# A change to a kernel

A Trainium2 kernel in Tile. Each change is traced through the code before it is run; then its result is given, and at the end why.

## The inputs

From the reference program:

~~~python
kernel_name = 'mk_adj_preln_d2_adj_256_8f8e17'
def setup_inputs(seed: int = 0):
    np.random.seed(seed)
    _w = jnp.asarray
    def _rec_inputs():
        import jax
        import jax.numpy as jnp
        _gk = jax.random.key(seed)
        x = -0.0005207 + 1.001 * jax.random.normal(jax.random.fold_in(_gk, 1), (8, 2048, 256), jnp.float32)
        _w = (1.0 + jnp.arange(2048, dtype=jnp.float32)) ** -0.5
        _w = _w / _w.mean()
        _pij = jnp.clip(0.0078125 * _w[:, None] * _w[None, :], 0.0, 1.0)
        _a = jax.random.uniform(jax.random.fold_in(_gk, 2), (2048, 2048)) < _pij
        adj = _a.astype(jnp.int32)
        return x, adj
    x, adj = _rec_inputs()
    def _L0_gnn_setup():
        import jax, jax.numpy as jnp
        import numpy as np
        import math
        CHUNK = 256
        NUM_HEADS = 4
        EPS = 1e-05
        key = jax.random.key(seed)
        ks = jax.random.split(key, 12)
        B, N, F = (4, 2048, 256)
        x = jax.random.normal(ks[0], (B, N, F), dtype=jnp.float32)
        adj_matrix = jax.random.randint(ks[1], (N, N), 0, 2, dtype=jnp.int32)
        s = 1.0 / math.sqrt(F)
        Wq = jax.random.normal(ks[2], (F, F), dtype=jnp.float32) * s
        bq = jnp.zeros((F,), dtype=jnp.float32)
        Wk = jax.random.normal(ks[3], (F, F), dtype=jnp.float32) * s
        bk = jnp.zeros((F,), dtype=jnp.float32)
        Wv = jax.random.normal(ks[4], (F, F), dtype=jnp.float32) * s
        bv = jnp.zeros((F,), dtype=jnp.float32)
        Wo = jax.random.normal(ks[5], (F, F), dtype=jnp.float32) * s
        bo = jnp.zeros((F,), dtype=jnp.float32)
        gamma = jnp.ones((F,), dtype=jnp.float32)
        beta = jnp.zeros((F,), dtype=jnp.float32)
        return {'x': x, 'adj_matrix': adj_matrix, 'Wq': Wq, 'bq': bq, 'Wk': Wk, 'bk': bk, 'Wv': Wv, 'bv': bv, 'Wo': Wo, 'bo': bo, 'gamma': gamma, 'beta': beta}
    _L0_gnn_all = _L0_gnn_setup()
    _L0_gnn_in = {k: v for k, v in _L0_gnn_all.items() if k in ('Wq', 'bq', 'Wk', 'bk', 'Wv', 'bv', 'Wo', 'bo', 'gamma', 'beta', )}
    del _L0_gnn_all
    def _L1_gnn_setup():
        import jax, jax.numpy as jnp
        import numpy as np
        IN_F = 256
        OUT_F = 256
        ALPHA = 0.01
        NEG_INF = -1000000000.0
        key = jax.random.key(seed)
        k_inp, k_adj, k_W, k_a = jax.random.split(key, 4)
        inp = jax.random.normal(k_inp, (8, 2048, IN_F), dtype=jnp.float32)
        adj = jax.random.randint(k_adj, (2048, 2048), 0, 2, dtype=jnp.int32)
        gain = 1.414
        lim_W = gain * np.sqrt(6.0 / (IN_F + OUT_F))
        W = jax.random.uniform(k_W, (IN_F, OUT_F), minval=-lim_W, maxval=lim_W, dtype=jnp.float32)
        lim_a = gain * np.sqrt(6.0 / (2 * OUT_F + 1))
        a = jax.random.uniform(k_a, (2 * OUT_F, 1), minval=-lim_a, maxval=lim_a, dtype=jnp.float32)
        return {'inp': inp, 'adj': adj, 'W': W, 'a': a}
    _L1_gnn_all = _L1_gnn_setup()
    _L1_gnn_in = {k: v for k, v in _L1_gnn_all.items() if k in ('W', 'a', )}
    del _L1_gnn_all
    return {
        "x": x,
        "adj": adj,
        "L0_gnn_Wq": _L0_gnn_in["Wq"],
        "L0_gnn_bq": _L0_gnn_in["bq"],
        "L0_gnn_Wk": _L0_gnn_in["Wk"],
        "L0_gnn_bk": _L0_gnn_in["bk"],
        "L0_gnn_Wv": _L0_gnn_in["Wv"],
        "L0_gnn_bv": _L0_gnn_in["bv"],
        "L0_gnn_Wo": _L0_gnn_in["Wo"],
        "L0_gnn_bo": _L0_gnn_in["bo"],
        "L0_gnn_gamma": _L0_gnn_in["gamma"],
        "L0_gnn_beta": _L0_gnn_in["beta"],
        "L1_gnn_W": _L1_gnn_in["W"],
        "L1_gnn_a": _L1_gnn_in["a"],
    }
~~~

## The kernel

This version passes the check below.

~~~python
from contextlib import ExitStack
import concourse.bass as bass
import concourse.tile as tile
from concourse import mybir
from concourse.masks import make_identity
from concourse._compat import with_exitstack
F32 = mybir.dt.float32
BF16 = mybir.dt.bfloat16
I32 = mybir.dt.int32
I8 = mybir.dt.int8
AF = mybir.ActivationFunctionType
ALU = mybir.AluOpType
AX = mybir.AxisListType
PSUM = bass.MemoryType.PSUM
P = 128
EPS = 1e-5
HEADS = 4
CHUNK = 256
CLIP = 10.0
SLOPE = 0.01
SHIFT = 30.0
@with_exitstack
def gnn_two_layers(
    ctx: ExitStack,
    tc: tile.TileContext,
    x: bass.AP,
    adj: bass.AP,
    wq: bass.AP,
    bq: bass.AP,
    wk: bass.AP,
    bk: bass.AP,
    wv: bass.AP,
    bv: bass.AP,
    wo: bass.AP,
    bo: bass.AP,
    gamma: bass.AP,
    beta: bass.AP,
    w1: bass.AP,
    a1: bass.AP,
    out: bass.AP,
):
    nc = tc.nc
    B, N, F = x.shape
    FC = F // P
    DH = F // HEADS
    NP = HEADS // 2
    NT = N // P
    NB = 512
    TB = NB // P
    NNB = N // NB
    NCH = N // CHUNK
    KT = CHUNK // P
    SC = float(DH) ** 0.5
    assert F == 256 and DH == 64 and N % NB == 0 and KT == 2
    const = ctx.enter_context(tc.tile_pool(name="const", bufs=1))
    xpool = ctx.enter_context(tc.tile_pool(name="xpool", bufs=2))
    small = ctx.enter_context(tc.tile_pool(name="small", bufs=4))
    ps = ctx.enter_context(tc.tile_pool(name="ps", bufs=2, space=PSUM))
    def ps_s():
        return ps.tile([P, 2, 512], F32, tag="s", name="ps_s")
    def ps_m():
        return ps.tile([P, 512], F32, tag="m", name="ps_m", bufs=4)
    nc.scalar.preload_act_table_set("natural_log_exp_and_others")
    work = ctx.enter_context(tc.tile_pool(name="work", bufs=2, reuse_waits="tile"))
    ident = const.tile([P, P], F32, name="ident")
    make_identity(nc, ident)
    ident_b = const.tile([P, P], BF16, name="ident_b")
    nc.vector.tensor_copy(ident_b, ident)
    neghalf = const.tile([P, TB], F32, name="neghalf")
    nc.gpsimd.memset(neghalf, -0.5)
    negshift = const.tile([P, 1], F32, name="negshift")
    nc.gpsimd.memset(negshift, -SHIFT)
    ones = const.tile([P, DH], F32, name="ones")
    nc.gpsimd.memset(ones, 1.0)
    wqT = const.tile([P, FC, F], F32, name="wqT")
    wkT = const.tile([P, FC, F], F32, name="wkT")
    wvT = const.tile([P, FC, F], F32, name="wvT")
    woT = const.tile([P, FC, F], F32, name="woT")
    w1s = const.tile([P, FC, F + 2], F32, name="w1s")
    bounds = [const.tile([P, NT, NB], I8, name=f"bound{nb}") for nb in range(NNB)]
    lone = const.tile([P, NT], F32, name="lone")
    missing = const.tile([P, NT, 2], F32, name="missing")
    g = const.tile([P, NT, F + 1], F32, name="g")
    nc.gpsimd.memset(g[:, :, F:F + 1], 1.0)
    def row(src):
        return bass.AP(tensor=src.tensor, offset=src.offset, ap=[[0, P], [1, F]])
    def row_bcast(src, name):
        t = const.tile([P, F], F32, name=name)
        nc.sync.dma_start(t, row(src))
        return t
    def column(src, name):
        t = const.tile([P, FC], F32, name=name)
        nc.sync.dma_start(t, src.rearrange("(c p) -> p c", p=P))
        return t
    def load_x(b, nb, tag, bufs):
        t = xpool.tile([P, TB, F], F32, tag=tag, name=tag, bufs=bufs)
        nc.sync.dma_start(t, x[b, nb * NB:(nb + 1) * NB, :].rearrange("(t p) f -> p t f", p=P))
        return t
    def hn_tile(name="hn"):
        return work.tile([P, 2, F], F32, tag="hn", name=name, bufs=5)
    def first(piece):
        piece.first = True
        return piece
    def load_weight(w):
        raw = hn_tile("raw")
        nc.sync.dma_start(raw, w.rearrange("(c p) f -> p c f", p=P))
        return raw
    def turn_weight(raw, wT):
        pt = ps_m()
        for di in range(FC):
            for do in range(FC):
                k = di * FC + do
                nc.tensor.transpose(pt[:, k * P:(k + 1) * P], raw[:, do, di * P:(di + 1) * P], ident)
        nc.vector.tensor_copy(wT.rearrange("p c f -> p (c f)"), pt)
    HALF = N // 2
    def load_rows(t, half):
        rows = xpool.tile([P, HALF], I32, tag="x", name="rows", bufs=NNB)
        nc.sync.dma_start(rows, adj[t * P:(t + 1) * P, half * HALF:(half + 1) * HALF])
        return rows
    def missing_of(rows, t, half):
        z = work.tile([P, HALF], BF16, tag="hn", name="z", bufs=5)
        nc.vector.tensor_scalar(
            z, rows, 0.0, 0.0, op0=ALU.is_equal, op1=ALU.add, accum_out=missing[:, t, half:half + 1]
        )
        return z
    def turn_missing(z):
        pt = ps.tile([P, 8, P], BF16, tag="m", name="ps_z", bufs=4)
        for k in range(8):
            nc.tensor.transpose(pt[:, k, :], z[:, k * P:(k + 1) * P], ident_b)
        return pt
    def keep_bounds(pt, t, half):
        nc.scalar.activation(
            bounds[t // TB][:, half * 8:(half + 1) * 8, (t % TB) * P:(t % TB + 1) * P], pt, AF.Copy,
            scale=-2.0 * CLIP * SC, bias=CLIP * SC,
        )
    def find_lone():
        nc.vector.tensor_reduce(lone, missing, AX.X, ALU.add)
        nc.vector.tensor_scalar(lone, lone, float(N), None, op0=ALU.is_equal)
    def adjacency(t0):
        got = {}
        parts = [(t0 + i, half) for i in range(TB) for half in range(2)]
        def load(i):
            got[i] = load_rows(*parts[i])
        def find(i):
            got[i] = missing_of(got[i], *parts[i])
        def turn(i):
            got[i] = turn_missing(got[i])
        def keep(i):
            keep_bounds(got.pop(i), *parts[i])
        todo = {}
        for i in range(len(parts)):
            for at, piece in ((2 * i - 4, load), (2 * i, find), (2 * i, turn)):
                todo.setdefault(at, []).append(lambda piece=piece, i=i: piece(i))
            todo.setdefault(2 * i + 1, []).append(first(lambda i=i: keep(i)))
        return todo
    def norm_stats(t4, mv, tiles):
        for t in tiles:
            stats = small.tile([P, 6], F32, tag="stats", name="stats")
            nc.vector.bn_stats(stats, t4[:, t, :])
            nc.vector.bn_aggr(mv[:, t, :], stats)
    def norm_power(mv, rn):
        ve = small.tile([P, TB], F32, tag="ve", name="ve", bufs=2)
        nc.vector.tensor_scalar_add(ve, mv[:, :, 1], EPS)
        nc.gpsimd.tensor_tensor(rn[:, 0, :], ve, neghalf, op=ALU.pow)
    def norm_shift(mv, rn):
        nc.vector.scalar_tensor_tensor(
            rn[:, 1, :], mv[:, :, 0], -1.0, rn[:, 0, :], op0=ALU.mult, op1=ALU.mult
        )
    def norm_tiles(tag, bufs):
        mv = small.tile([P, TB, 2], F32, tag="mv", name="mv")
        rn = small.tile([P, 2, TB], F32, tag=tag, name=tag, bufs=bufs)
        return mv, rn
    def normed(t4, rn, t2):
        hn = hn_tile()
        for i in range(2):
            t = 2 * t2 + i
            nc.scalar.activation(
                hn[:, i, :], t4[:, t, :], AF.Relu, bias=rn[:, 1, t:t + 1], scale=rn[:, 0, t:t + 1]
            )
        return hn
    def transposed(hns, c):
        pt = ps_m()
        for t in range(TB):
            nc.tensor.transpose(pt[:, t * P:(t + 1) * P], hns[t // 2][:, t % 2, c * P:(c + 1) * P], ident)
        return pt
    class Projection:
        def __init__(self, b):
            self.b = b
            self.q = self.k = self.v = None
            self.x, self.mv, self.rn, self.hns, self.hT = {}, {}, {}, {}, {}
        def load(self, nb):
            self.x[nb] = load_x(self.b, nb, "xp", 2)
        def stats(self, nb, tiles):
            if tiles[0] == 0:
                self.mv[nb], self.rn[nb] = norm_tiles("krn", 2 * NNB)
            norm_stats(self.x[nb], self.mv[nb], tiles)
            if tiles[-1] == TB - 1:
                norm_power(self.mv[nb], self.rn[nb])
        def shift(self, nb):
            norm_shift(self.mv[nb], self.rn[nb])
        def norm(self, nb, t2):
            self.hns.setdefault(nb, []).append(normed(self.x[nb], self.rn[nb], t2))
        def turn(self, nb, c):
            if c == 0:
                self.hT[nb] = work.tile([P, FC, NB], F32, tag="hT", name="hT")
            pt = transposed(self.hns[nb], c)
            if c == 0:
                nc.vector.tensor_copy(self.hT[nb][:, 0, :], pt)
            else:
                nc.scalar.activation(self.hT[nb][:, 1, :], pt, AF.Copy)
        def tiles(self):
            self.q = [work.tile([P, N], F32, tag=f"q{i}", name=f"q{i}", bufs=1) for i in range(NP)]
            self.k = [work.tile([P, N], F32, tag=f"k{i}", name=f"k{i}", bufs=1) for i in range(NP)]
        def qk(self, nb):
            cols = slice(nb * NB, (nb + 1) * NB)
            for w, b_c, dst in ((wqT, bq_c, self.q), (wkT, bk_c, self.k)):
                for do in range(FC):
                    pp = ps_m()
                    for di in range(FC):
                        nc.tensor.matmul(
                            pp, w[:, di, do * P:(do + 1) * P], self.hT[nb][:, di, :],
                            start=di == 0, stop=di == FC - 1,
                        )
                    nc.scalar.activation(dst[do][:, cols], pp, AF.Identity, bias=b_c[:, do:do + 1])
        def values(self, nb):
            if self.v is None:
                self.v = work.tile([P, NT, F], F32, tag="v", name="v", bufs=1)
            for t2 in range(TB // 2):
                pp = ps_m()
                for i in range(2):
                    t = 2 * t2 + i
                    for di in range(FC):
                        nc.tensor.matmul(
                            pp[:, i * F:(i + 1) * F], self.hT[nb][:, di, t * P:(t + 1) * P], wvT[:, di, :],
                            start=di == 0, stop=di == FC - 1,
                        )
                t0 = nb * TB + 2 * t2
                nc.vector.tensor_tensor(
                    self.v[:, t0:t0 + 2, :], pp.rearrange("p (i f) -> p i f", i=2),
                    bv_r[:, None, :].to_broadcast([P, 2, F]), op=ALU.add,
                )
    class Attention:
        STEPS = [(nb, p, j) for nb in range(NNB) for p in range(NP) for j in range(NCH)]
        def __init__(self, proj):
            self.q, self.k, self.v = proj.q, proj.k, proj.v
            self.es, self.both, self.num, self.rz, self.ctxT = {}, {}, {}, {}, {}
        def front(self, n):
            nb, p, j = self.STEPS[n]
            ss = []
            for kt in range(KT):
                mt = j * KT + kt
                s = ps_s()
                for i in range(2):
                    nc.tensor.matmul(
                        s[:, i, :], self.k[p][i * DH:(i + 1) * DH, mt * P:(mt + 1) * P],
                        self.q[p][i * DH:(i + 1) * DH, nb * NB:(nb + 1) * NB], start=True, stop=True,
                    )
                ss.append(s)
            es = self.es[n] = []
            for kt in range(KT):
                mt = j * KT + kt
                e = work.tile([P, 2, NB], F32, tag="e", name="e", bufs=6)
                nc.vector.scalar_tensor_tensor(
                    e, ss[kt], -CLIP * SC, bounds[nb][:, mt, :][:, None, :].to_broadcast([P, 2, NB]),
                    op0=ALU.max, op1=ALU.min,
                )
                nc.scalar.activation(e, e, AF.Exp, scale=1.0 / SC)
                es.append(e)
            both = self.both[n] = work.tile([P, 2, NB], F32, tag="both", name="both")
            nc.gpsimd.tensor_tensor(both, es[0], es[1], op=ALU.add)
        def back(self, n):
            nb, p, j = self.STEPS[n]
            es, both = self.es.pop(n), self.both.pop(n)
            num = self.num[n] = ps_m()
            for kt in range(KT):
                for i in range(2):
                    h = 2 * p + i
                    nc.tensor.matmul(
                        num[i * DH:(i + 1) * DH, :], self.v[:, j * KT + kt, h * DH:(h + 1) * DH],
                        es[kt][:, i, :], start=kt == 0, stop=kt == KT - 1,
                    )
            total = ps_m()
            for i in range(2):
                nc.tensor.matmul(total[i * DH:(i + 1) * DH, :], ones, both[:, i, :], start=True, stop=True)
            rz = self.rz[n] = work.tile([P, NB], F32, tag="rz", name="rz", bufs=3)
            nc.scalar.activation(rz, total, AF.Ln)
            nc.scalar.activation(rz, rz, AF.Exp, scale=-1.0)
        def close(self, n):
            nb, p, j = self.STEPS[n]
            num, rz = self.num.pop(n), self.rz.pop(n)
            if (p, j) == (0, 0):
                self.ctxT[nb] = work.tile([P, NP, NB], F32, tag="ctx", name="ctxT")
            dst = self.ctxT[nb][:, p, :]
            if j == 0:
                nc.vector.tensor_tensor(dst, num, rz, op=ALU.mult)
            else:
                nc.vector.tensor_tensor(rz, num, rz, op=ALU.mult)
                nc.gpsimd.tensor_tensor(dst, dst, rz, op=ALU.add)
    class Between:
        def __init__(self, nb, proj, attention, sd, sums):
            self.nb, self.proj, self.attention, self.sd, self.sums = nb, proj, attention, sd, sums
            self.hn0, self.pp, self.hns = {}, {}, []
        def load(self):
            self.x4 = load_x(self.proj.b, self.nb, "x", NNB)
        def residual(self, t2):
            self.hn0[t2] = normed(self.x4, self.proj.rn[self.nb], t2)
        def output(self, t2):
            ctxT = self.attention.ctxT[self.nb]
            pp = self.pp[t2] = ps_m()
            for i in range(2):
                t = 2 * t2 + i
                for c in range(FC):
                    nc.tensor.matmul(
                        pp[:, i * F:(i + 1) * F], ctxT[:, c, t * P:(t + 1) * P], woT[:, c, :],
                        start=c == 0, stop=c == FC - 1,
                    )
        def take(self, t2):
            if t2 == 0:
                self.o4 = work.tile([P, TB, F], F32, tag="o4", name="o4", bufs=1)
                self.mv, self.rn = norm_tiles("rn", 4)
            nc.vector.tensor_tensor(
                self.o4[:, 2 * t2:2 * t2 + 2, :], self.pp[t2].rearrange("p (i f) -> p i f", i=2),
                self.hn0[t2], op=ALU.add,
            )
        def bias(self):
            nc.vector.tensor_tensor(
                self.o4, self.o4, bo_r[:, None, :].to_broadcast([P, TB, F]), op=ALU.add
            )
        def stats(self, tiles):
            norm_stats(self.o4, self.mv, tiles)
            if tiles[-1] == TB - 1:
                norm_power(self.mv, self.rn)
        def shift(self):
            norm_shift(self.mv, self.rn)
        def scaled(self):
            for t in range(TB):
                o = self.o4[:, t, :]
                nc.scalar.activation(
                    o, o, AF.Identity, bias=self.rn[:, 1, t:t + 1], scale=self.rn[:, 0, t:t + 1]
                )
        def gamma(self):
            nc.vector.tensor_tensor(
                self.o4, self.o4, gamma_r[:, None, :].to_broadcast([P, TB, F]), op=ALU.mult
            )
        def beta(self):
            nc.vector.tensor_tensor(
                self.o4, self.o4, beta_r[:, None, :].to_broadcast([P, TB, F]), op=ALU.add
            )
        def add(self):
            nc.gpsimd.tensor_tensor(self.x4, self.x4, self.o4, op=ALU.add)
        def stats1(self, tiles):
            if tiles[0] == 0:
                self.mv1, self.rn1 = norm_tiles("rn", 4)
            norm_stats(self.x4, self.mv1, tiles)
            if tiles[-1] == TB - 1:
                norm_power(self.mv1, self.rn1)
        def shift1(self):
            norm_shift(self.mv1, self.rn1)
        def norm1(self, t2):
            self.hns.append(normed(self.x4, self.rn1, t2))
        def turn1(self, c):
            self.pt = transposed(self.hns, c)
        def keep1(self, c):
            if c == 0:
                self.hT = work.tile([P, FC, NB], F32, tag="hT", name="hT")
            nc.scalar.activation(
                self.hT[:, c, :], self.pt, AF.Copy, accum_out=self.sums[:, self.nb, c:c + 1]
            )
        def values(self, t):
            pp = self.pp[t] = ps_m()
            for di in range(FC):
                nc.tensor.matmul(
                    pp[:, 0:F + 2], self.hT[:, di, t * P:(t + 1) * P], w1s[:, di, :],
                    start=di == 0, stop=di == FC - 1,
                )
        def keep(self, t):
            pp = self.pp[t]
            at = self.nb * TB + t
            nc.scalar.activation(g[:, at, 0:F], pp[:, 0:F], AF.Copy)
            nc.vector.tensor_copy(self.sd[:, :, at], pp[:, F:F + 2])
        def beside(self):
            return {
                0: [self.load],
                2: [lambda: self.residual(0), lambda: self.output(0)],
                3: [lambda: self.take(0), lambda: self.residual(1), lambda: self.output(1)],
                4: [lambda: self.take(1)],
                5: [self.bias],
                6: [lambda: self.stats(range(0, 2))],
                7: [lambda: self.stats(range(2, 4))],
                8: [self.shift, self.scaled],
                9: [self.gamma],
                10: [self.beta, self.add],
                11: [lambda: self.stats1(range(0, 2))],
                12: [lambda: self.stats1(range(2, 4))],
                13: [self.shift1, lambda: self.norm1(0), lambda: self.norm1(1)],
                14: [lambda: self.turn1(0)],
                15: [lambda: self.keep1(0), lambda: self.turn1(1)],
                16: [lambda: self.keep1(1), lambda: self.values(0)],
                17: [lambda: self.keep(0), lambda: self.values(1)],
                18: [lambda: self.keep(1), lambda: self.values(2)],
                19: [lambda: self.keep(2), lambda: self.values(3)],
                20: [lambda: self.keep(3)],
            }
    class Layer1:
        def __init__(self, b, xs, sd, sums):
            self.b, self.xs, self.sd, self.sums = b, xs, sd, sums
            self.src = {}
        def mean(self):
            hsum = small.tile([P, FC], F32, tag="hsum", name="hsum", bufs=1)
            nc.vector.tensor_reduce(hsum, self.sums.rearrange("p n c -> p c n"), AX.X, ALU.add)
            pm = ps_m()[:, 0:F]
            for c in range(FC):
                nc.tensor.matmul(
                    pm, hsum[:, c:c + 1].to_broadcast([P, P]), w1s[:, c, 0:F], start=c == 0, stop=c == FC - 1
                )
            self.average = work.tile([P, F], F32, tag="mean", name="mean", bufs=1)
            nc.scalar.activation(self.average, pm, AF.Relu, scale=1.0 / N)
        def targets(self):
            self.cd = small.tile([P, 2, NT], F32, tag="cd", name="cd", bufs=2)
            nc.scalar.activation(self.cd[:, 0, :], self.sd[:, 1, :], AF.Exp)
            nc.scalar.activation(self.cd[:, 1, :], self.sd[:, 1, :], AF.Exp, scale=SLOPE, bias=negshift)
        def sources(self, nb):
            pt = ps_m() if nb < 2 or nb % 2 else ps_s()[:, 0, :]
            for i in range(TB):
                t = TB * nb + i
                nc.tensor.transpose(
                    pt[:, i * P:(i + 1) * P], self.sd[:, 0, t:t + 1].to_broadcast([P, P]), ident
                )
            self.src[nb] = work.tile([P, NB], F32, tag="hn", name="src", bufs=5)
            nc.scalar.activation(self.src[nb], pt, AF.Exp, scale=1.0 - SLOPE, bias=negshift)
        def weights(self, nb, j2):
            w = work.tile([P, 2, NB], F32, tag="e", name="w", bufs=6)
            for i in range(2):
                j = 2 * j2 + i
                nc.vector.tensor_scalar(
                    w[:, i, :], self.src[nb], self.cd[:, 0, j:j + 1], self.cd[:, 1, j:j + 1],
                    op0=ALU.mult, op1=ALU.max,
                )
            nc.vector.scalar_tensor_tensor(
                w, bounds[nb][:, 2 * j2:2 * j2 + 2, :], 0.0, w, op0=ALU.is_gt, op1=ALU.mult
            )
            return w
        def accumulators(self, nb):
            if nb % 2 == 0:
                return [a[:, i, :] for a in (ps_s(), ps_s()) for i in range(2)]
            return [ps_m() for _ in range(TB)]
        def products(self, accs, w, j2):
            for i in range(2):
                j = 2 * j2 + i
                for t in range(TB):
                    nc.tensor.matmul(
                        accs[t][:, 0:F + 1], w[:, i, t * P:(t + 1) * P], g[:, j, :],
                        start=j == 0, stop=j == NT - 1,
                    )
        def finish(self, nb, accs):
            x4 = self.xs[nb]
            for t in range(TB):
                acc = accs[t]
                rz = small.tile([P, 1], F32, tag="rz1", name="rz1")
                nc.vector.tensor_scalar(rz, acc[:, F:F + 1], 1e-37, None, op0=ALU.max)
                nc.vector.reciprocal(rz, rz)
                r = work.tile([P, F], F32, tag="r", name="r")
                nc.scalar.activation(r, acc[:, 0:F], AF.Relu, scale=rz)
                nc.vector.scalar_tensor_tensor(
                    r, self.average, lone[:, nb * TB + t:nb * TB + t + 1], r, op0=ALU.mult, op1=ALU.add
                )
                nc.gpsimd.tensor_tensor(x4[:, t, :], x4[:, t, :], r, op=ALU.add)
            nc.sync.dma_start(out[self.b, nb * NB:(nb + 1) * NB, :].rearrange("(t p) f -> p t f", p=P), x4)
    E = mybir.EngineType
    ctx.enter_context(tc.manual_schedule(engines={E.PE, E.DVE, E.Activation, E.Pool}))
    STEPS = len(Attention.STEPS)
    PER = STEPS // NNB
    proj = Projection(0)
    raws = {}
    proj.load(0)
    for name, w in (("q", wq), ("k", wk), ("v", wv)):
        raws[name] = load_weight(w)
    bq_c = column(bq, "bq_c")
    bk_c = column(bk, "bk_c")
    bv_r = row_bcast(bv, "bv_r")
    proj.load(1)
    nearest = [(t, half) for t in range(TB) for half in range(2)]
    rows = {i: load_rows(*nearest[i]) for i in range(4)}
    proj.stats(0, range(TB))
    for name, wT in (("q", wqT), ("k", wkT), ("v", wvT)):
        turn_weight(raws[name], wT)
    proj.shift(0)
    proj.norm(0, 0)
    proj.norm(0, 1)
    proj.turn(0, 0)
    proj.turn(0, 1)
    proj.tiles()
    bo_r = row_bcast(bo, "bo_r")
    gamma_r = row_bcast(gamma, "gamma_r")
    beta_r = row_bcast(beta, "beta_r")
    for nb in range(NNB):
        if nb + 1 < NNB:
            proj.stats(nb + 1, range(TB))
            proj.shift(nb + 1)
            proj.norm(nb + 1, 0)
            proj.norm(nb + 1, 1)
        for i in (2 * nb, 2 * nb + 1):
            pt = turn_missing(missing_of(rows.pop(i), *nearest[i]))
            keep_bounds(pt, *nearest[i])
            if i + 4 < len(nearest):
                rows[i + 4] = load_rows(*nearest[i + 4])
        proj.qk(nb)
        if nb + 1 < NNB:
            proj.turn(nb + 1, 0)
            proj.turn(nb + 1, 1)
        if nb + 2 < NNB:
            proj.load(nb + 2)
        proj.values(nb)
    def layer1_weight():
        nc.sync.dma_start(w1s[:, :, 0:F], w1.rearrange("(c p) f -> p c f", p=P))
    def layer1_vector(i):
        a_r = work.tile([P, F], F32, tag="r", name="a_r")
        nc.sync.dma_start(a_r, row(a1[i * F:(i + 1) * F, 0]))
        prod = hn_tile("prod")
        for c in range(FC):
            nc.vector.scalar_tensor_tensor(
                prod[:, c, :], w1s[:, c, 0:F], 1.0, a_r, op0=ALU.mult, op1=ALU.mult,
                accum_out=w1s[:, c, F + i:F + i + 1],
            )
    once = {
        1: [lambda: raws.update(o=load_weight(wo)), layer1_weight],
        4: [lambda: turn_weight(raws["o"], woT)],
        5: [lambda: layer1_vector(0)],
        6: [lambda: layer1_vector(1)],
        NNB * PER - PER: [find_lone],
    }
    for nb in range(1, NNB):
        for at, pieces in adjacency(nb * TB).items():
            once.setdefault(max((nb - 1) * PER + at, 0), []).extend(pieces)
    for piece in once.pop(0):
        piece()
    att = Attention(proj)
    att.front(0)
    for b in range(B):
        sd = small.tile([P, 2, NT], F32, tag="sd", name="sd", bufs=2)
        sums = small.tile([P, NNB, FC], F32, tag="sums", name="sums", bufs=2)
        blocks = [Between(nb, proj, att, sd, sums) for nb in range(NNB)]
        last = blocks[NNB - 1]
        ahead = Projection(b + 1) if b + 1 < B else None
        todo = {}
        def at(n, *pieces):
            todo.setdefault(n, []).extend(pieces)
        for nb in range(NNB - 1):
            for n, pieces in blocks[nb].beside().items():
                at((nb + 1) * PER + n, *pieces)
        if b == 0:
            for n, pieces in once.items():
                at(n, *pieces)
        at(STEPS - 6, last.load)
        at(STEPS, lambda: last.residual(0), lambda: last.residual(1))
        if ahead:
            for nb in range(NNB):
                start = 2 + PER * nb - (nb > 0)
                if nb == 0:
                    ahead.load(0)
                else:
                    at(start - 8, lambda nb=nb: ahead.load(nb))
                at(start, lambda nb=nb: ahead.stats(nb, range(0, 2)))
                at(start + 1, lambda nb=nb: ahead.stats(nb, range(2, 4)))
                at(start + 2, lambda nb=nb: ahead.shift(nb))
            at(STEPS - 11, lambda: ahead.load(0))
            at(STEPS - 10, lambda: ahead.load(1))
            at(STEPS - 5, lambda: ahead.norm(0, 0))
            at(STEPS - 4, lambda: ahead.norm(0, 1))
            at(STEPS - 3, lambda: ahead.turn(0, 0))
            at(STEPS - 2, lambda: ahead.turn(0, 1))
        for n in range(1, STEPS + 1):
            pieces = todo.pop(n, [])
            for piece in pieces:
                if hasattr(piece, "first"):
                    piece()
            if n < STEPS:
                att.front(n)
            att.back(n - 1)
            if n >= 2:
                att.close(n - 2)
            for piece in pieces:
                if not hasattr(piece, "first"):
                    piece()
        late = [piece for n in sorted(todo) for piece in todo[n]]
        def some(k):
            for _ in range(min(k, len(late))):
                late.pop(0)()
        att.close(STEPS - 1)
        if ahead:
            ahead.norm(1, 0)
            ahead.norm(1, 1)
            ahead.tiles()
            some(2)
            ahead.qk(0)
        some(2)
        last.output(0)
        last.output(1)
        last.take(0)
        last.take(1)
        last.bias()
        last.stats(range(TB))
        some(2)
        if ahead:
            ahead.load(2)
            ahead.turn(1, 0)
            ahead.turn(1, 1)
            ahead.values(0)
        last.shift()
        last.scaled()
        last.gamma()
        last.beta()
        last.add()
        some(len(late))
        if ahead:
            ahead.norm(2, 0)
            ahead.norm(2, 1)
            ahead.load(3)
            ahead.qk(1)
        last.stats1(range(TB))
        last.shift1()
        if ahead:
            ahead.turn(2, 0)
            ahead.turn(2, 1)
            ahead.values(1)
        last.norm1(0)
        last.norm1(1)
        if ahead:
            ahead.norm(3, 0)
            ahead.norm(3, 1)
            ahead.qk(2)
        last.turn1(0)
        last.keep1(0)
        last.turn1(1)
        last.keep1(1)
        if ahead:
            ahead.values(2)
            ahead.turn(3, 0)
            ahead.turn(3, 1)
        for t in range(TB):
            last.values(t)
            last.keep(t)
        one = Layer1(b, [blk.x4 for blk in blocks], sd, sums)
        if ahead:
            ahead.qk(3)
        one.targets()
        one.sources(0)
        one.sources(1)
        if ahead:
            ahead.values(3)
        one.mean()
        pieces = [(nb, j2) for nb in range(NNB) for j2 in range(NT // 2)]
        ws, accs, done = {}, {}, None
        for i in range(2):
            ws[i] = one.weights(*pieces[i])
        for i, (nb, j2) in enumerate(pieces):
            if i + 2 < len(pieces):
                ws[i + 2] = one.weights(*pieces[i + 2])
            if j2 == 0:
                accs[nb] = one.accumulators(nb)
            if j2 == 2 and nb + 1 < NNB and nb + 1 not in one.src:
                one.sources(nb + 1)
            one.products(accs[nb], ws.pop(i), j2)
            if j2 == 1 and nb > 0:
                one.finish(nb - 1, accs.pop(nb - 1))
            if ahead and i == len(pieces) - 3:
                proj = ahead
                att = Attention(proj)
                att.front(0)
        one.finish(NNB - 1, accs.pop(NNB - 1))
_INS = [
    "x", "adj", "L0_gnn_Wq", "L0_gnn_bq", "L0_gnn_Wk", "L0_gnn_bk", "L0_gnn_Wv", "L0_gnn_bv",
    "L0_gnn_Wo", "L0_gnn_bo", "L0_gnn_gamma", "L0_gnn_beta", "L1_gnn_W", "L1_gnn_a",
]
def kernel(**inputs):
    import numpy as _np
    import concourse.bacc as _bacc
    import concourse.tile as _tile
    from concourse import mybir as _mybir
    from concourse.bass_utils import run_bass_kernel_spmd as _run
    nc = _bacc.Bacc("TRN2", target_bir_lowering=False, num_devices=1)
    arrays, args = {}, []
    for name in _INS:
        a = _np.ascontiguousarray(inputs[name])
        arrays[f"in_{name}_dram"] = a
        args.append(nc.dram_tensor(f"in_{name}_dram", a.shape, _mybir.dt.from_np(a.dtype), kind="ExternalInput").ap())
    shape = tuple(arrays["in_x_dram"].shape)
    args.append(nc.dram_tensor("out_0_dram", shape, F32, kind="ExternalOutput").ap())
    with _tile.TileContext(nc) as tc:
        gnn_two_layers(tc, *args)
    r = _run(nc, [arrays], core_ids=[0])
    return r.results[0]["out_0_dram"]
~~~

## The check

Each version is built for the chip and then run in the instruction-level simulator with its race detector on. The run must end, and the outputs must be finite and agree with the reference within bounds. A version can fail by a data race, a semaphore race, a deadlock, NaN or inf, wrong values, a read of memory that it has not written, or a refusal by the build. The simulator fills memory that was never written with NaN and refuses most reads of bytes that still belong to an earlier tile. Tile gives a tile its slot at its first write; tiles of one tag take their slots in the order in which the code first writes them, while other ready work may be reordered; a deadlock over slots is found when the kernel is built.

## Change 1, to the kernel above

~~~diff
--- before.py
+++ after.py
@@ -58,8 +58,17 @@
     ps = ctx.enter_context(tc.tile_pool(name="ps", bufs=2, space=PSUM))
     def ps_s():
         return ps.tile([P, 2, 512], F32, tag="s", name="ps_s")
+    def ps_n():
+        return ps.tile([P, 512], F32, tag="n", name="ps_n")
+    def ps_t():
+        return ps.tile([P, 512], F32, tag="t", name="ps_t")
+    turn_about = [False, 0]
     def ps_m():
-        return ps.tile([P, 512], F32, tag="m", name="ps_m", bufs=4)
+        if turn_about[0]:
+            turn_about[1] += 1
+            if turn_about[1] % 2:
+                return ps_n()
+        return ps_t()
     nc.scalar.preload_act_table_set("natural_log_exp_and_others")
     work = ctx.enter_context(tc.tile_pool(name="work", bufs=2, reuse_waits="tile"))
     ident = const.tile([P, P], F32, name="ident")
@@ -124,7 +133,7 @@
         )
         return z
     def turn_missing(z):
-        pt = ps.tile([P, 8, P], BF16, tag="m", name="ps_z", bufs=4)
+        pt = ps.tile([P, 8, P], BF16, tag="t", name="ps_z")
         for k in range(8):
             nc.tensor.transpose(pt[:, k, :], z[:, k * P:(k + 1) * P], ident_b)
         return pt
@@ -239,63 +248,135 @@
                     self.v[:, t0:t0 + 2, :], pp.rearrange("p (i f) -> p i f", i=2),
                     bv_r[:, None, :].to_broadcast([P, 2, F]), op=ALU.add,
                 )
+    SYNC = mybir.DependencyInfo(mybir.DependencyClass.Sync, mybir.DependencyReason.DATA)
+    def fence(before, after):
+        nop = nc.sync.nop()
+        for x in before:
+            tc.add_manual_dep(nop.ins, x.ins.name, SYNC, reason="both write one bank of PSUM")
+        for x in after:
+            tc.add_manual_dep(x.ins, nop.ins.name, SYNC, reason="both write one bank of PSUM")
     class Attention:
         STEPS = [(nb, p, j) for nb in range(NNB) for p in range(NP) for j in range(NCH)]
         def __init__(self, proj):
             self.q, self.k, self.v = proj.q, proj.k, proj.v
-            self.es, self.both, self.num, self.rz, self.ctxT = {}, {}, {}, {}, {}
-        def front(self, n):
+            self.s, self.e, self.both, self.num, self.total, self.rz, self.ctxT = ({} for _ in range(7))
+        def logits(self, n, i, kt):
             nb, p, j = self.STEPS[n]
-            ss = []
-            for kt in range(KT):
-                mt = j * KT + kt
-                s = ps_s()
+            rows = slice(i * DH, (i + 1) * DH)
+            for c in range(2):
+                at = (j * KT + kt) * P + c * DH
+                nc.tensor.matmul(
+                    self.s[n][i][c * DH:(c + 1) * DH, kt, :], self.k[p][rows, at:at + DH],
+                    self.q[p][rows, nb * NB:(nb + 1) * NB], start=True, stop=True,
+                )
+        def values(self, n, half, kt, start=False, stop=False):
+            nb, p, j = self.STEPS[n]
+            rows = slice(half * DH, (half + 1) * DH)
+            made = []
+            for i in range(2):
+                h = 2 * p + i
+                made.append(nc.tensor.matmul(
+                    self.num[n][i * DH:(i + 1) * DH, :], self.v[rows, j * KT + kt, h * DH:(h + 1) * DH],
+                    self.e[n][rows, i * KT + kt, :], start=start, stop=stop,
+                ))
+            return made
+        def sums(self, n, half, start=False, stop=False):
+            rows = slice(half * DH, (half + 1) * DH)
+            return [
+                nc.tensor.matmul(
+                    self.total[n][i * DH:(i + 1) * DH, :], ones[rows, :], self.both[n][rows, i, :],
+                    start=start, stop=stop,
+                )
+                for i in range(2)
+            ]
+        def products(self, n, m):
+            if n is not None:
+                self.s[n] = [ps_s() for _ in range(2)]
+            if m is not None:
+                self.num[m] = ps_n()
+            if n is not None and m is not None:
+                self.logits(n, 0, 0)
+                self.values(m, 1, 0, start=True)
+                self.logits(n, 0, 1)
+                upper = self.values(m, 1, 1)
+                self.total[m] = ps_t()
+                lower_sums = self.sums(m, 0, start=True)
+                self.logits(n, 1, 0)
+                lower = self.values(m, 0, 0)
+                self.logits(n, 1, 1)
+                self.values(m, 0, 1, stop=True)
+                upper_sums = self.sums(m, 1, stop=True)
+                fence(upper, lower)
+                fence(lower_sums, upper_sums)
+            elif n is not None:
+                for kt in range(KT):
+                    for i in range(2):
+                        self.logits(n, i, kt)
+            elif m is not None:
+                nb, p, j = self.STEPS[m]
+                for kt in range(KT):
+                    for i in range(2):
+                        h = 2 * p + i
+                        nc.tensor.matmul(
+                            self.num[m][i * DH:(i + 1) * DH, :],
+                            self.v[:, j * KT + kt, h * DH:(h + 1) * DH], self.e[m][:, i * KT + kt, :],
+                            start=kt == 0, stop=kt == KT - 1,
+                        )
+                self.total[m] = ps_t()
                 for i in range(2):
                     nc.tensor.matmul(
-                        s[:, i, :], self.k[p][i * DH:(i + 1) * DH, mt * P:(mt + 1) * P],
-                        self.q[p][i * DH:(i + 1) * DH, nb * NB:(nb + 1) * NB], start=True, stop=True,
+                        self.total[m][i * DH:(i + 1) * DH, :], ones, self.both[m][:, i, :],
+                        start=True, stop=True,
                     )
-                ss.append(s)
-            es = self.es[n] = []
-            for kt in range(KT):
-                mt = j * KT + kt
-                e = work.tile([P, 2, NB], F32, tag="e", name="e", bufs=6)
-                nc.vector.scalar_tensor_tensor(
-                    e, ss[kt], -CLIP * SC, bounds[nb][:, mt, :][:, None, :].to_broadcast([P, 2, NB]),
-                    op0=ALU.max, op1=ALU.min,
-                )
-                nc.scalar.activation(e, e, AF.Exp, scale=1.0 / SC)
-                es.append(e)
-            both = self.both[n] = work.tile([P, 2, NB], F32, tag="both", name="both")
-            nc.gpsimd.tensor_tensor(both, es[0], es[1], op=ALU.add)
-        def back(self, n):
+        def exponentials(self, n, i):
             nb, p, j = self.STEPS[n]
-            es, both = self.es.pop(n), self.both.pop(n)
-            num = self.num[n] = ps_m()
-            for kt in range(KT):
-                for i in range(2):
-                    h = 2 * p + i
-                    nc.tensor.matmul(
-                        num[i * DH:(i + 1) * DH, :], self.v[:, j * KT + kt, h * DH:(h + 1) * DH],
-                        es[kt][:, i, :], start=kt == 0, stop=kt == KT - 1,
-                    )
-            total = ps_m()
-            for i in range(2):
-                nc.tensor.matmul(total[i * DH:(i + 1) * DH, :], ones, both[:, i, :], start=True, stop=True)
+            if i == 0:
+                self.e[n] = work.tile([P, 2 * KT, NB], F32, tag="e", name="e", bufs=3)
+            e = self.e[n][:, i * KT:(i + 1) * KT, :]
+            nc.vector.scalar_tensor_tensor(
+                e, self.s[n][i], -CLIP * SC, bounds[nb][:, j * KT:(j + 1) * KT, :], op0=ALU.max, op1=ALU.min
+            )
+            nc.scalar.activation(e, e, AF.Exp, scale=1.0 / SC)
+        def add(self, n):
+            self.both[n] = work.tile([P, 2, NB], F32, tag="both", name="both")
+            e = self.e[n].rearrange("p (i k) q -> p k i q", k=KT)
+            nc.gpsimd.tensor_tensor(self.both[n], e[:, 0], e[:, 1], op=ALU.add)
+        def invert(self, n):
             rz = self.rz[n] = work.tile([P, NB], F32, tag="rz", name="rz", bufs=3)
-            nc.scalar.activation(rz, total, AF.Ln)
+            nc.scalar.activation(rz, self.total.pop(n), AF.Ln)
             nc.scalar.activation(rz, rz, AF.Exp, scale=-1.0)
-        def close(self, n):
+            del self.e[n], self.both[n]
+        def scale(self, n):
             nb, p, j = self.STEPS[n]
-            num, rz = self.num.pop(n), self.rz.pop(n)
+            num, rz = self.num.pop(n), self.rz[n]
             if (p, j) == (0, 0):
                 self.ctxT[nb] = work.tile([P, NP, NB], F32, tag="ctx", name="ctxT")
-            dst = self.ctxT[nb][:, p, :]
-            if j == 0:
-                nc.vector.tensor_tensor(dst, num, rz, op=ALU.mult)
-            else:
-                nc.vector.tensor_tensor(rz, num, rz, op=ALU.mult)
+            dst = self.ctxT[nb][:, p, :] if j == 0 else rz
+            nc.vector.tensor_tensor(dst, num, rz, op=ALU.mult)
+        def gather(self, n):
+            nb, p, j = self.STEPS[n]
+            rz = self.rz.pop(n)
+            if j > 0:
+                dst = self.ctxT[nb][:, p, :]
                 nc.gpsimd.tensor_tensor(dst, dst, rz, op=ALU.add)
+        def period(self, n):
+            steps = len(self.STEPS)
+            front = n if n < steps else None
+            back = n - 2 if 0 <= n - 2 < steps else None
+            close = n - 3 if 0 <= n - 3 < steps else None
+            self.products(front, back)
+            if close is not None:
+                self.scale(close)
+            if front is not None:
+                self.exponentials(front, 0)
+            if 0 <= n - 1 < steps:
+                self.add(n - 1)
+            if back is not None:
+                self.invert(back)
+            if front is not None:
+                self.exponentials(front, 1)
+            if close is not None:
+                self.gather(close)
     class Between:
         def __init__(self, nb, proj, attention, sd, sums):
             self.nb, self.proj, self.attention, self.sd, self.sums = nb, proj, attention, sd, sums
@@ -344,7 +425,7 @@
             )
         def beta(self):
             nc.vector.tensor_tensor(
-                self.o4, self.o4, beta_r[:, None, :].to_broadcast([P, TB, F]), op=ALU.add
+                self.x4, self.x4, beta_r[:, None, :].to_broadcast([P, TB, F]), op=ALU.add
             )
         def add(self):
             nc.gpsimd.tensor_tensor(self.x4, self.x4, self.o4, op=ALU.add)
@@ -381,25 +462,24 @@
         def beside(self):
             return {
                 0: [self.load],
-                2: [lambda: self.residual(0), lambda: self.output(0)],
-                3: [lambda: self.take(0), lambda: self.residual(1), lambda: self.output(1)],
-                4: [lambda: self.take(1)],
-                5: [self.bias],
-                6: [lambda: self.stats(range(0, 2))],
-                7: [lambda: self.stats(range(2, 4))],
-                8: [self.shift, self.scaled],
-                9: [self.gamma],
-                10: [self.beta, self.add],
+                3: [lambda: self.residual(0), lambda: self.output(0)],
+                4: [first(lambda: self.take(0)), lambda: self.residual(1), lambda: self.output(1)],
+                5: [first(lambda: self.take(1))],
+                6: [self.bias],
+                7: [lambda: self.stats(range(0, 2))],
+                8: [lambda: self.stats(range(2, 4))],
+                9: [self.shift, self.scaled, self.beta],
+                10: [self.gamma, self.add],
                 11: [lambda: self.stats1(range(0, 2))],
                 12: [lambda: self.stats1(range(2, 4))],
                 13: [self.shift1, lambda: self.norm1(0), lambda: self.norm1(1)],
                 14: [lambda: self.turn1(0)],
-                15: [lambda: self.keep1(0), lambda: self.turn1(1)],
-                16: [lambda: self.keep1(1), lambda: self.values(0)],
-                17: [lambda: self.keep(0), lambda: self.values(1)],
-                18: [lambda: self.keep(1), lambda: self.values(2)],
-                19: [lambda: self.keep(2), lambda: self.values(3)],
-                20: [lambda: self.keep(3)],
+                15: [first(lambda: self.keep1(0)), lambda: self.turn1(1)],
+                16: [first(lambda: self.keep1(1)), lambda: self.values(0)],
+                17: [first(lambda: self.keep(0)), lambda: self.values(1)],
+                18: [first(lambda: self.keep(1)), lambda: self.values(2)],
+                19: [first(lambda: self.keep(2)), lambda: self.values(3)],
+                20: [first(lambda: self.keep(3))],
             }
     class Layer1:
         def __init__(self, b, xs, sd, sums):
@@ -428,25 +508,27 @@
                 )
             self.src[nb] = work.tile([P, NB], F32, tag="hn", name="src", bufs=5)
             nc.scalar.activation(self.src[nb], pt, AF.Exp, scale=1.0 - SLOPE, bias=negshift)
-        def weights(self, nb, j2):
-            w = work.tile([P, 2, NB], F32, tag="e", name="w", bufs=6)
-            for i in range(2):
-                j = 2 * j2 + i
+        def weights(self, nb, j4):
+            w = work.tile([P, 4, NB], F32, tag="e", name="w", bufs=3)
+            for i in range(4):
+                j = 4 * j4 + i
                 nc.vector.tensor_scalar(
                     w[:, i, :], self.src[nb], self.cd[:, 0, j:j + 1], self.cd[:, 1, j:j + 1],
                     op0=ALU.mult, op1=ALU.max,
                 )
-            nc.vector.scalar_tensor_tensor(
-                w, bounds[nb][:, 2 * j2:2 * j2 + 2, :], 0.0, w, op0=ALU.is_gt, op1=ALU.mult
-            )
+                if i % 2:
+                    two = w[:, i - 1:i + 1, :]
+                    nc.vector.scalar_tensor_tensor(
+                        two, bounds[nb][:, j - 1:j + 1, :], 0.0, two, op0=ALU.is_gt, op1=ALU.mult
+                    )
             return w
         def accumulators(self, nb):
             if nb % 2 == 0:
                 return [a[:, i, :] for a in (ps_s(), ps_s()) for i in range(2)]
-            return [ps_m() for _ in range(TB)]
-        def products(self, accs, w, j2):
-            for i in range(2):
-                j = 2 * j2 + i
+            return [ps_n(), ps_t(), ps_n(), ps_t()]
+        def products(self, accs, w, j4):
+            for i in range(4):
+                j = 4 * j4 + i
                 for t in range(TB):
                     nc.tensor.matmul(
                         accs[t][:, 0:F + 1], w[:, i, t * P:(t + 1) * P], g[:, j, :],
@@ -471,6 +553,7 @@
     STEPS = len(Attention.STEPS)
     PER = STEPS // NNB
     proj = Projection(0)
+    turn_about[0] = True
     raws = {}
     proj.load(0)
     for name, w in (("q", wq), ("k", wk), ("v", wv)):
@@ -535,7 +618,8 @@
     for piece in once.pop(0):
         piece()
     att = Attention(proj)
-    att.front(0)
+    att.period(0)
+    att.period(1)
     for b in range(B):
         sd = small.tile([P, 2, NT], F32, tag="sd", name="sd", bufs=2)
         sums = small.tile([P, NNB, FC], F32, tag="sums", name="sums", bufs=2)
@@ -569,16 +653,18 @@
             at(STEPS - 4, lambda: ahead.norm(0, 1))
             at(STEPS - 3, lambda: ahead.turn(0, 0))
             at(STEPS - 2, lambda: ahead.turn(0, 1))
-        for n in range(1, STEPS + 1):
+            at(STEPS, ahead.tiles, lambda: ahead.norm(1, 0), lambda: ahead.norm(1, 1), lambda: ahead.qk(0))
+        turn_about[0] = False
+        for n in sorted(todo):
+            if n < 2:
+                for piece in todo.pop(n):
+                    piece()
+        for n in range(2, STEPS + 2):
             pieces = todo.pop(n, [])
             for piece in pieces:
                 if hasattr(piece, "first"):
                     piece()
-            if n < STEPS:
-                att.front(n)
-            att.back(n - 1)
-            if n >= 2:
-                att.close(n - 2)
+            att.period(n)
             for piece in pieces:
                 if not hasattr(piece, "first"):
                     piece()
@@ -586,13 +672,8 @@
         def some(k):
             for _ in range(min(k, len(late))):
                 late.pop(0)()
-        att.close(STEPS - 1)
-        if ahead:
-            ahead.norm(1, 0)
-            ahead.norm(1, 1)
-            ahead.tiles()
-            some(2)
-            ahead.qk(0)
+        turn_about[0] = True
+        att.period(STEPS + 2)
         some(2)
         last.output(0)
         last.output(1)
@@ -649,24 +730,24 @@
         if ahead:
             ahead.values(3)
         one.mean()
-        pieces = [(nb, j2) for nb in range(NNB) for j2 in range(NT // 2)]
-        ws, accs, done = {}, {}, None
-        for i in range(2):
-            ws[i] = one.weights(*pieces[i])
-        for i, (nb, j2) in enumerate(pieces):
-            if i + 2 < len(pieces):
-                ws[i + 2] = one.weights(*pieces[i + 2])
-            if j2 == 0:
+        pieces = [(nb, j4) for nb in range(NNB) for j4 in range(NT // 4)]
+        ws, accs = {0: one.weights(0, 0)}, {}
+        for i, (nb, j4) in enumerate(pieces):
+            if i + 1 < len(pieces):
+                ws[i + 1] = one.weights(*pieces[i + 1])
+            if j4 == 0:
                 accs[nb] = one.accumulators(nb)
-            if j2 == 2 and nb + 1 < NNB and nb + 1 not in one.src:
+            if j4 == 1 and nb + 1 < NNB and nb + 1 not in one.src:
                 one.sources(nb + 1)
-            one.products(accs[nb], ws.pop(i), j2)
-            if j2 == 1 and nb > 0:
+            one.products(accs[nb], ws.pop(i), j4)
+            if j4 == 0 and nb > 0:
                 one.finish(nb - 1, accs.pop(nb - 1))
             if ahead and i == len(pieces) - 3:
                 proj = ahead
                 att = Attention(proj)
-                att.front(0)
+                att.period(0)
+            if ahead and i == len(pieces) - 2:
+                att.period(1)
         one.finish(NNB - 1, accs.pop(NNB - 1))
 _INS = [
     "x", "adj", "L0_gnn_Wq", "L0_gnn_bq", "L0_gnn_Wk", "L0_gnn_bk", "L0_gnn_Wv", "L0_gnn_bv",
~~~

### Trace

1. Hunks in order.
- PSUM: tag "m" (bufs=4) is replaced by tags "n" and "t", each with the pool's bufs=2. `ps_m` alternates n/t while `turn_about[0]` is set and otherwise gives "t".
- `turn_missing`: `ps_z` moves to tag "t".
- `fence` is new: a `nc.sync.nop()` with manual Sync edges. `Attention` is rebuilt: matmuls on 64-row and 64-column tiles, `s[n][i]` per head, `e` [P,4,NB] with bufs=3, `num` on "n", `total` on "t", and `period`.
- `beta` adds into `x4` instead of `o4`.
- `beside` is retimed, and the PSUM readers are marked `first`.
- `Layer1.weights` takes four key tiles. Odd-nb accumulators are n,t,n,t.
- `period(0)` and `period(1)` run before the loop, which now runs n=2..65. `ahead.tiles`, `norm(1,·)` and `qk(0)` move to step 64, and `period(66)` follows the loop.
- The layer 1 loop runs over j4.

2. Space. PSUM: s 2×2 banks, n 2, t 2, total 8 of 8. `ps_z` is 8×128×2 B = 2 KiB, one bank. SBUF tag "e" is 3×8 KiB = 24 KiB, previously 6×4 KiB. Both totals are unchanged.

3. Constants. NT=16, NNB=4, NCH=8, STEPS=64, PER=16. The order `tc.manual_schedule` keeps is not in the printed lines. The slot count below takes each listed engine in code order.

4. Tag "n" inside the loop. `products(front, back)` allocates `num[n-2]`, and `scale(close)` reads `num[n-3]` afterwards in the same period. In period 5, `num[3]` takes the slot of `num[1]`, which `scale(1)` read in period 4. At most two are live. `scale(n-3)` on DVE needs `invert(n-3)` from the previous period, which is already issued, so two slots suffice.

5. Tag "s". `s[n]` takes both slots. The logits of period n wait for `exponentials(n-1, 0/1)`, both written in period n-1. `exponentials(n,0)` needs an "e" slot. With bufs=3 that is the slot of `e[n-3]`, read by `values` in period n-1 and by `add` in period n-2, so it is free.

6. Tag "t" inside the loop, with `turn_about[0] = False`. `total[n-2]` is written and read by `invert` within period n. Side tiles come after `period` and are read as `first` in the next step.
- Can two side tiles span one period? Adjacency for batch 0 turns at (nb-1)·16+2i and keeps at the next step, over steps 0–15, 16–31 and 32–47.
- Block 0 starts at step 16. Step 19 allocates `output(0)`, A. In step 20 `take(0)` goes first, then total, then `output(1)` B and adjacency turn Z (at=4). Step 21 runs `take(1)` and keep first, then total.
- Live together after period 20 are B and Z, since `invert` has already read total. Both readers precede period 21, so the slots come free.
- At step 30 `turn1(0)` and the turn for i=7 again make two, and both are read first at step 31. Steps 32–35 hold block 0's `values(t)` and, on even steps, a turn. Step 35 holds `values(3)` and block 1's `output(0)`, and step 36 reads both first.
- `ahead.turn` at steps 61 and 62 writes and copies within one piece. The loop has no slot cycle.

7. The move of `qk(0)` to step 64. It runs after `period(64)`, and the last logits are in period 63, so the bufs=1 q/k tiles of the old batch are finished. `ahead.values(0)` takes "v" after `period(65)` has read the old v. At step 64, block 2's piece 16 allocates `values(0)` on "t" and holds it until `keep(0)`, first at step 65. `qk(0)` then cycles four tiles through the other slot, each read by ACT immediately. At step 65 `values(1)` is held. `late` holds keep(1), values(2), keep(2), values(3), keep(3), and each `some(2)` frees one tile and takes one.

8. Tail, alternating n/t. After `period(66)` no `num` is live. With one side tile held, `last.output(0)` and `last.output(1)` take one n and one t, or the reverse, so at most two are live per tag.

9. Tag "hn" (5 slots) at step 64, in piece order. Block 2's hns were read by `turn1` at steps 62 and 63. `last.residual` takes two and `ahead.norm(1,·)` takes two, making four. They are released by `take` and `turn(1,·)` before `norm(2,·)`.

10. Layer 1 slots.
- i=0 takes s,s. i=4 takes n,t,n,t, then `finish(0)`.
- i=5 runs `sources(2)` on `ps_s`, freed by `finish(0)`. i=8 takes s,s, then `finish(1)`. i=9 runs `sources(3)` on `ps_m`, which is free. i=12 takes n,t,n,t, then `finish(2)`.
- i=13 runs `period(0)` and i=14 runs `period(1)`, with back None, so only "s" is used.
- Tag "e" allocation order is ws13, ws14, e0, ws15, e1. ws15 needs ws13 released, which products(13) has done. e1 comes after products(14), leaving e0, ws15 and e1 live, which is three. In the next period, e2 needs ws15 released, and products(15) precedes it.

11. Accumulation bits. The Trainium skill, "PSUM — Partial Sum Buffer", states that a first matmul clears the bits of its bank only on the quadrants it writes. `values(m,1,0,start=True)` writes i=0 on partitions 0–63 and i=1 on 64–127, which are disjoint quadrants. Three more pairs accumulate, covering both key halves and both kt. `total` starts with the lower half and adds the upper half. Each logit matmul is a single group in bank kt on quadrants c. The sums are complete.

12. Row tiles in one bank. The same page states that writes from different row tiles into one bank collide unless software synchronises them.
- `num`: upper rows come first, then lower. `fence(upper, lower)` makes the first lower pair wait for the last upper pair. The Trainium skill, "TensorE: Matmul & The Clock Gate", states that matmuls start and end in program order, which covers the earlier upper pair and the later lower pair.
- `total`: `fence(lower_sums, upper_sums)` orders its two halves.
- `s[n][i]` is written only from rows i·64.
- The nop is traced after its dependents, yet the edges run upper → nop → lower with no cycle on PE. SP is outside the manual set.
- Could a DMA blocked on a slot stand before the nop on SP? Loads into "xp" and "x" wait for readers written earlier in the code. How Tile places the nop, and whether it accepts an edge to a later-traced instruction, is not in the printed lines.

13. Values. `e[:, i*KT+kt]` pairs with `s[i][:, kt]` and `bounds[nb][:, j*2:j*2+2]`. `add` sums k=0 and k=1 per head. Bounds for nb=1 finish at step 15, before front 16.
- `ctxT`: the last gather for block nb is in period (nb+1)·16+2, and `output(0)` is at +3.
- `beta` into `x4` at piece 9 follows `residual(1)` at piece 4, giving x+β+o·γ, the same sum as before.
- `once[1]` runs through the `n < 2` loop, `woT` is ready at step 4, and layer 1 covers j=0..15.

14. Weighing. No certain fault appears. Slots fit at every counted point and the accumulation groups are complete. The riskiest new access is the lower-row write into the `num` bank, closed by `fence(upper, lower)`. The remaining risk lies in how the builder and race detector treat the late nop, which could give a PSUM race report or a refusal. The forecast is a pass.

Verdict before the run: it passes the check (chance of passing: 66 in 100).

### Result

The version passed the check.

## Why change 1 passed

A near version failed with a data race:

~~~text
PsumBankConflict: PSUM bank conflict (core 0): PE WRITE(ps_n_579) and the earlier PE WRITE(ps_n_579) both use PSUM bank 0, partitions 0-31, and nothing orders them: the earlier instruction is PE instruction #275 and engine PE is only synchronized with PE instructions through #268. PSUM collision: two Tensor Engine matmuls from different row tiles (stationary operands at SBUF partitions 64 and 0, tiling mode 64x64) write the same PSUM bank quadrant (partitions 0-63 and 0-63) without ordering. The PE array runs different row tiles of one tiling mode concurrently; on trn2 this is NRT error 1004 (PSUM_COLLISION) at 4 or more fp32 columns per matmul and silently wrong sums at 1-2 columns.
[cut]
~~~

From that version to this one:

~~~diff
--- before.py
+++ after.py
@@ -249,10 +249,11 @@
                     bv_r[:, None, :].to_broadcast([P, 2, F]), op=ALU.add,
                 )
-    def waits_for(after, before):
-        tc.add_manual_dep(
-            after.ins, before.ins.name,
-            mybir.DependencyInfo(mybir.DependencyClass.Sync, mybir.DependencyReason.DATA),
-            reason="both write one bank of PSUM",
-        )
+    SYNC = mybir.DependencyInfo(mybir.DependencyClass.Sync, mybir.DependencyReason.DATA)
+    def fence(before, after):
+        nop = nc.sync.nop()
+        for x in before:
+            tc.add_manual_dep(nop.ins, x.ins.name, SYNC, reason="both write one bank of PSUM")
+        for x in after:
+            tc.add_manual_dep(x.ins, nop.ins.name, SYNC, reason="both write one bank of PSUM")
     class Attention:
         STEPS = [(nb, p, j) for nb in range(NNB) for p in range(NP) for j in range(NCH)]
@@ -306,7 +307,6 @@
                 self.values(m, 0, 1, stop=True)
                 upper_sums = self.sums(m, 1, stop=True)
-                for i in range(2):
-                    waits_for(lower[i], upper[i])
-                    waits_for(upper_sums[i], lower_sums[i])
+                fence(upper, lower)
+                fence(lower_sums, upper_sums)
             elif n is not None:
                 for kt in range(KT):
~~~

The weak place is the `num` bank. `values` writes `self.num[n][i * DH:(i + 1) * DH, :]` first from `self.v` rows 64–127, then from rows 0–63, on the same partitions. The Trainium skill, "PSUM — Partial Sum Buffer", gives the rule: different row tiles may not write one bank × quadrant together, and software must order them. The message agrees, and these matmuls have 512 columns, well above its 4. The earlier kernel needed no order here, since its `num` matmuls took all 128 rows of `self.v`.

The near version used `waits_for(lower[i], upper[i])`, a direct edge from PE to PE. The message shows that no wait covered the pair: `ps_n_579`, stationary partitions 64 and 0, the earlier write #275, PE synchronised only through #268. The pair is likely `upper[0]` and `lower[0]`. `upper[0]` is the seventh matmul of `products`, which fits 275 − 268 = 7 at one id per matmul. How the builder lowers a same-engine edge is not printed.

`fence(upper, lower)` routes the edge through `nc.sync.nop()`, so the order crosses engines, and the simulator reported no conflict. `fence(lower_sums, upper_sums)` does the same for `total`; removing it alone is not run. A run on the chip is also not run.

The trace in hindsight. Step 12 decided it: it found the two row tiles writing the `num` and `total` banks and closed them with the two `fence` calls. No step that the verdict rests on is found false. Step 10 is loose where it says that e2 needs ws15 released: e0 frees a slot as well, since `values` in period 2 reads it for the last time before e2 is first written. Step 3 rested on left-out lines, taking code order per engine under `tc.manual_schedule`. Step 12 also did, for the placing of the nop on SP and for edges to a later-traced instruction. The result does not show the order kept or where the nop was placed, but it settles what these were used for, in the build and the simulator: the edges were accepted, no slot cycle arose, and no conflict was reported. Step 12 did not ask why the edge passes through SP rather than directly between matmuls; the near version's message shows the direct edge left the pair unordered.

To carry over. When a change splits one accumulation into matmuls of one tiling mode whose stationary operands start at different SBUF partitions but write the same PSUM bank and quadrant, check that the later row tile really waits for the earlier one to complete. Here a manual edge from PE to PE left the pair unordered in the simulator, and an edge through another engine ordered it.
